# A change to a kernel

A Trainium2 kernel in Tile for eight cores. Each change is traced through the code before it is run; then its result is given, and at the end why.

## The inputs

From the reference program:

~~~python
kernel_name = 'mk_adaln_d2_jaxref_r8_d7e0b1'
~~~

The reference program's inputs, by name, type and shape, before any split over the cores:

~~~text
L0_attn_x: bfloat16 [1, 2048, 128]
L0_attn_W_q: bfloat16 [128, 128]
L0_attn_W_dkv: bfloat16 [128, 32]
L0_attn_W_uk: bfloat16 [32, 128]
L0_attn_W_uv: bfloat16 [32, 128]
L0_attn_W_o: bfloat16 [128, 128]
L0_attn_ln_gamma: bfloat16 [32]
L0_attn_ln_beta: bfloat16 [32]
L0_ffn_Wr: bfloat16 [8, 128]
L0_ffn_W1: bfloat16 [8, 128, 512]
L0_ffn_W2: bfloat16 [8, 512, 128]
L0_c: bfloat16 [1, 128]
L0_wmod: bfloat16 [128, 768]
L1_attn_Wq: bfloat16 [16, 8, 8]
L1_attn_Wk: bfloat16 [16, 8, 8]
L1_attn_Wv: bfloat16 [16, 8, 8]
L1_attn_Wo: bfloat16 [128, 128]
L1_ffn_gate_w: bfloat16 [8, 128]
L1_ffn_expert_gate: bfloat16 [8, 352, 128]
L1_ffn_expert_up: bfloat16 [8, 352, 128]
L1_ffn_expert_down: bfloat16 [8, 128, 352]
L1_ffn_shared_gate: bfloat16 [352, 128]
L1_ffn_shared_up: bfloat16 [352, 128]
L1_ffn_shared_down: bfloat16 [128, 352]
L1_c: bfloat16 [1, 128]
L1_wmod: bfloat16 [128, 768]
~~~

## The kernel

This version passes the check below. Parts that the changes do not touch are left out, as marked.

~~~python
import math
from contextlib import ExitStack, nullcontext
import numpy as np
import concourse.bass as bass
import concourse.tile as tile
from concourse import mybir
FP32 = mybir.dt.float32
FP16 = mybir.dt.float16
BF16 = mybir.dt.bfloat16
U32 = mybir.dt.uint32
I32 = mybir.dt.int32
AF = mybir.ActivationFunctionType
ALU = mybir.AluOpType
AX = mybir.AxisListType
T, D, H, HD, NC = 2048, 128, 16, 8, 8
Q = T // NC
EPS = 1e-5
GROUPS = [list(range(8))]
BIG = -30000.0
ALL = ("core_a", "core_b", "hbm")
def input_shard_spec():
    return {f"L1_ffn_expert_{n}": (ALL, None, None) for n in ("gate", "up", "down")}
def _tables():
# ... lines 24 to 28 left out
    for c in range(NC):
        pos = (8 * np.arange(Q) + c).astype(np.float32)
        for p in range(128):
            d = p % 16
            if d < 8:
                ang = (pos * inv[d % 4]).astype(np.float32)
                rope[c, p, 0] = np.cos(ang) * s4
                rope[c, p, 1] = np.sin(ang) * s4 * (-1.0 if d < 4 else 1.0)
        for k in range(128):
            r, i = k // 16, k % 16
            seg = i + (1 if r > c else 0)
            for g in range(4):
                amask[c, 32 * g + seg, k] = 1.0
        for p in range(128):
            col[c, p, (p // 16) % 2] = 1.0
            col[c, p, 4] = 1.0 if p % 16 == 8 else 0.0
        for c2 in range(NC):
            col[c, :, 8 + c2] = 1.0 if c2 < c else 0.0
            col[c, :, 16 + c2] = 0.0
    bmask = np.zeros((128, 2, 32), np.float16)
    for g in range(4):
        for r in range(17):
            for j in range(16):
                bmask[32 * g + r, 0, j] = BIG if r > j else 0.0
                bmask[32 * g + r, 1, j] = BIG
                bmask[32 * g + r, 1, 16 + j] = BIG if r > j else 0.0
    bd = np.zeros((128, 16), np.float32)
    for p in range(128):
        bd[p, p // 8] = 1.0
    thr = np.tile(512.0 * np.arange(9, dtype=np.float32)[None], (128, 1))
    iota8 = np.tile(np.arange(8, dtype=np.float32)[None], (128, 1))
# ... lines 60 to 62 left out
def kernel(tc, ins, outs):
# ... lines 64 to 71 left out
    V, S, G, PE = nc.vector, nc.scalar, nc.gpsimd, nc.tensor
    pid = nc.sync.partition_id()
    with ExitStack() as st:
        wp = st.enter_context(tc.tile_pool(name="w", bufs=1))
        sp = st.enter_context(tc.tile_pool(name="s", bufs=2))
        def wt(shape, dt, name):
            return wp.tile(shape, dt, name=name)
# ... lines 79 to 118 left out
        for j, pre in ((1, "expert"), (0, "shared")):
            for n in ("gate", "up", "down"):
                src = ins[f"L1_ffn_{pre}_{n}"]
                src = src[0] if j else src[:, :]
                if n == "down":
                    nc.sync.dma_start(out=rdn[:, j], in_=src)
                else:
                    nc.sync.dma_start(out=raw[n][0][:, j], in_=src[0:256, :].rearrange("(c p) d -> p c d", p=128))
                    nc.sync.dma_start(out=raw[n][1][:, j], in_=src[256:352, :])
# ... lines 128 to 144 left out
        def load_ffn0():
            G.tensor_copy(w1[0:1, 0, 0:1], kvf[0:1, 1, 0:1])
            G.tensor_copy(w1[0:1, 4, 0:1], kvf[0:1, 1, 0:1])
            for e in range(0, 8, 2):
                G.tensor_copy(w2[0:1, e, 0, 0:1], kvf[0:1, 1, 0:1])
            for hh in range(2):
                es = slice(4 * hh, 4 * hh + 4)
                nc.sync.dma_start(out=w1[:, es], in_=ins["L0_ffn_W1"][es].rearrange("e d f -> d e f"))
            for hh in range(4):
                es = slice(2 * hh, 2 * hh + 2)
                nc.sync.dma_start(out=w2[:, es], in_=ins["L0_ffn_W2"][es].rearrange("e (c p) d -> p e c d", p=128))
        econst = wt([128, 16], FP32, "econst")
        nhalf = wt([128, 2], FP32, "nhalf")
# ... lines 158 to 162 left out
        junk = wt([128, 2], FP32, "junk")
        bq = wt([128, 128], FP16, "bq")
        ones32 = wt([128, 128], FP32, "ones32")
        m16 = [wt([128, 2, 128], FP16, f"m16_{i}") for i in range(4)]
        vv = wt([128, 16, 16, 9], BF16, "vv")
        pts = [wt([128, 16, 2, Q], BF16, f"pt{i}") for i in range(2)]
        def padded(src, name):
            dst = wt([src.shape[0], 2, 2, 8, 16], BF16, name)
            G.memset(dst[:], 0.0)
            sv = src[:].rearrange("p (f h d) -> p f h d", f=2, h=8)
            G.tensor_copy(dst[:, 0, :, :, 0:8], sv)
            G.tensor_copy(dst[:, 1, :, :, 0:4], sv[:, :, :, 4:8])
            G.tensor_copy(dst[:, 1, :, :, 4:8], sv[:, :, :, 0:4])
            return dst
        def fills_a():
            for i in range(4):
                G.memset(m16[i][:], 0.0)
            G.memset(bq[:], 0.0)
            G.memset(ones32[:], 1.0)
        def fills_b():
            G.tensor_copy(bq[:, 0:16], bm[:, 0, 0:16])
            G.memset(vv[:, :, :, 8:9], 1.0)
            for i in range(2):
                for p in range(8):
                    lo = 128 * (p // 4)
                    if 32 * p > lo:
                        G.memset(pts[i][:, 2 * p : 2 * p + 2, :, lo : 32 * p], 0.0)
        def silu_a(l):
            c32 = sp.tile([128, 4], FP32, name=f"c32{l}")
            V.tensor_copy(c32[:, 0:1], cvec[:, l : l + 1])
            S.activation(c32[:, 1:2], c32[:, 0:1], AF.Exp, scale=-1.0)
            return c32
        def silu_b(l, c32):
            V.tensor_scalar(c32[:, 2:3], c32[:, 1:2], 1.0, None, ALU.add)
            V.reciprocal(c32[:, 3:4], c32[:, 2:3])
            cs = wt([128, 128], FP16, f"cs{l}")
            V.tensor_scalar(cs[:], c32[:, 0:1].to_broadcast([128, 128]), c32[:, 3:4], None, ALU.mult)
            return cs
        def mods_mm(l, cs, pool):
            ps = pool.tile([128, 512], FP32, name="ps_m", tag="misc")
            for j, k in enumerate((0, 1, 3, 4)):
                PE.matmul(ps[:, j : j + 1], wmod[l][:, 128 * k : 128 * k + 128], cs[:, 0:1], start=True, stop=True)
            return ps
        def mods(l, ps):
            mc = wt([128, 4], FP32, f"mc{l}")
            V.tensor_copy(mc[:], ps[:, 0:4])
            V.tensor_scalar(mc[:, 1:4:2], mc[:, 1:4:2], 1.0, None, ALU.add)
            return mc
        def gates_mm(l, cs, pool):
            ps = pool.tile([128, 512], FP32, name="ps_g", tag="misc")
            for j, k in enumerate((2, 5)):
                PE.matmul(ps[:, 128 + 128 * j : 256 + 128 * j], cs[:], wmod[l][:, 128 * k : 128 * k + 128], start=True, stop=True)
            graw = wt([128, 2, 128], FP32, f"graw{l}")
            S.activation(graw[:], ps[:, 128:384].rearrange("p (a b) -> p a b", a=2), AF.Copy)
            return graw
        def gates(l, graw):
            gr = wt([128, 2, 128], FP32, f"gr{l}")
            sg = sp.tile([128, 2, 128], FP32, name="sgn")
            G.tensor_scalar(sg[:], graw[:], 0.0, 2.0, ALU.is_ge, ALU.mult)
            G.tensor_scalar(sg[:], sg[:], -1.0, None, ALU.add)
            ng = sp.tile([128, 2, 128], FP32, name="nabs")
            G.tensor_tensor(ng[:], sg[:], graw[:], ALU.mult)
            G.tensor_scalar(ng[:], ng[:], 0.25, None, ALU.max)
            G.tensor_tensor(gr[:], sg[:], ng[:], ALU.mult)
            woa = wt([128, 128], FP16, f"woa{l}")
            G.tensor_tensor(woa[:], wo[l][:], gr[:, 0], ALU.mult)
            return gr, woa
        def norm(src, name, mid=None):
            n, f = src.shape[1], src.shape[2]
            bs = sp.tile([128, 2, 6], FP32, name="bs")
            mv = sp.tile([128, 2, 2], FP32, name="mv")
            for t in range(n):
                V.bn_stats(bs[:, t], src[:, t])
                V.bn_aggr(mv[:, t], bs[:, t])
            rs = sp.tile([128, 2], FP32, name="rs")
            G.tensor_scalar(rs[:], mv[:, :, 1], EPS, None, ALU.add)
            G.tensor_tensor(rs[:], rs[:], nhalf[:], ALU.pow)
            if mid is not None:
                mid()
            xn = sp.tile([128, n, f], FP32, name=name)
            for t in range(n):
                V.tensor_scalar(xn[:, t], src[:, t], mv[:, t, 0:1], rs[:, t : t + 1], ALU.subtract, ALU.mult)
            return xn
        def ht(xn, mc, j, pool, want32=False, tag1="misc", tag2="misc", hfirst=False, **kw):
            ps = [pool.tile([128, 512], FP32, name="ps_t0", tag=tag1, **(kw if tag1 == tag2 else {})), pool.tile([128, 512], FP32, name="ps_t1", tag=tag2, **kw)]
            h = sp.tile([128, Q], FP16, name="hT")
            h32 = sp.tile([128, Q], FP32, name="hT32") if want32 else None
            half = [slice(128 * t, 128 * t + 128) for t in range(2)]
            for t in range(2):
                PE.transpose(ps[t][:, 0:128], xn[:, t], idf)
            bias, scale = mc[:, j : j + 1], mc[:, j + 1 : j + 2]
            if hfirst:
                for out in (h, h32):
                    S.activation(out[:, half[0]], ps[0][:, 0:128], AF.Identity, bias=bias, scale=scale)
                    V.tensor_scalar(out[:, half[1]], ps[1][:, 0:128], scale, bias, ALU.mult, ALU.add)
            elif want32:
                for t in range(2):
                    S.activation(h[:, half[t]], ps[t][:, 0:128], AF.Identity, bias=bias, scale=scale)
                    V.tensor_scalar(h32[:, half[1 - t]], ps[1 - t][:, 0:128], scale, bias, ALU.mult, ALU.add)
            else:
                S.activation(h[:, half[0]], ps[0][:, 0:128], AF.Identity, bias=bias, scale=scale)
                V.tensor_scalar(h[:, half[1]], ps[1][:, 0:128], scale, bias, ALU.mult, ALU.add)
            return h, h32
        kv = wt([128, 3, 8, Q], FP16, "kv")
        kvf = kv[:].rearrange("p h r f -> p h (r f)")
        def perm(ap):
            return ap.rearrange("p (i b) -> p b i", b=16)
        def unp(ap):
            return ap.rearrange("p (b i) -> p b i", i=16)
        def gather(kmine, vmine):
            with tc.collective(replica_groups=GROUPS, shared_outs=[kv[:]], sems=3) as cc:
                srcs = (kmine[:, 0], vmine[:], kmine[:, 1])
                for sem, slot, src in zip(cc.sems, (0, 2, 1), srcs):
                    cc.remote_dma_broadcast_einops(kv[:, slot], src, remote_sem=sem, repeat="R p f -> S p R f")
                for sem, slot in zip(cc.sems, (0, 2, 1)):
                    cc.wait_inc(sem, 16, acquire=[kv[:, slot]])
        def heat(ps, n):
            for _ in range(n):
                PE.matmul(ps, idb, w1[:, 0, 0:256], start=True, stop=True, skip_group_check=True)
        def attention(qm, woa, xres, xname, sub=False, warm=None):
            with tc.tile_pool(name="ps_s", bufs=3 if sub else 6, space=bass.MemoryType.PSUM) as pss, tc.tile_pool(
                name="ps_a", bufs=1, space=bass.MemoryType.PSUM
            ) as psa:
                acc = psa.tile([128, 2, 16, 9], FP32, name="acc")
                groups = [(f, i, sd) for f in range(2) for sd in range(2) for i in range(2)]
                qe = {}
                def fill(f, sd, unit, q_ap):
                    if sub:
                        ps = pss.tile([128, 2, 512], FP32, name="S")
                        banks = [ps[:, g] for g in range(2)]
                    else:
                        banks = [pss.tile([128, 512], FP32, name="S")[:] for _ in range(2)]
                    views, heads, o = [], [], 0
                    for p in unit:
                        w0 = Q - 32 * p
                        heads.append([b[:, o : o + 2 * w0].rearrange("p (e w) -> p e w", e=2) for b in banks])
                        if sub:
                            views.append(ps[:, :, o : o + 2 * w0].rearrange("p g (e w) -> p g e w", e=2))
                        o += 2 * w0
                    def emit():
                        for k, p in enumerate(unit):
                            for e in range(2):
                                for g in range(2):
                                    rows = slice(64 * sd + 32 * g, 64 * sd + 32 * g + 32)
                                    PE.matmul(
                                        heads[k][g][:, e],
                                        kvf[rows, f, bass.ds(2 * p + e, 128, 16)],
                                        q_ap[rows, 32 * p : Q],
                                        start=(k == 0 and e == 0),
                                        stop=False,
                                        skip_group_check=True,
                                    )
                                yield
                        for k, p in enumerate(unit):
                            for g in range(2):
                                rows = slice(64 * sd + 32 * g, 64 * sd + 32 * g + 32)
                                PE.matmul(heads[k][g][:, :, 0:32], am[rows, :], bm[rows], start=False, stop=True, skip_group_check=True)
                            yield
                    return views if sub else heads, emit()
                def run(*gens):
                    live = list(gens)
                    while live:
                        live = [x for x in live if next(x, 0) is None]
                mxa = {}
                def mfill(n, unit):
                    f, i, sd = groups[n]
                    return fill(f, sd, unit, qm[:, f, i])
                def efill(n, unit):
                    f, i, sd = groups[n]
                    return fill(f, sd, unit, qe[n])
                def mstep(n, unit, views, via_act):
                    if unit[0] == 0:
                        mxa[n] = sp.tile([128, 2, 2, Q], FP16, name="mx")
                    heads = [(p, ps, g) for g in range(2) for p, ps in zip(unit, views)]
                    if via_act:
                        heads = [(p, ps, g) for p, ps in zip(unit, views) for g in range(2)]
                    for p, ps, g in heads:
                        a, ps = mxa[n][:, g, :, 32 * p : Q], ps[g]
                        if p == 0:
                            S.activation(a, ps, AF.Copy)
                            continue
                        if via_act and p < 5:
                            cp = sp.tile([128, 2, Q], FP16, name="mcp", bufs=6)
                            S.activation(cp[:, :, 32 * p : Q], ps, AF.Copy)
                            ps = cp[:, :, 32 * p : Q]
                        V.tensor_tensor(a, ps, a, ALU.max)
                mfs = {}
                def mf_a(n):
                    mfs[n] = mm = sp.tile([128, 2, Q], FP16, name="mm")
                    V.tensor_tensor(mm[:], mxa[n][:, :, 0], mxa[n][:, :, 1], ALU.max)
                def mf_b(n):
                    f, i, sd = groups[n]
                    mm = mfs[n]
                    tp = psa.tile([128, 2, 2, 128], FP16, name="tp")
                    for g in range(2):
                        for t in range(2):
                            PE.transpose(tp[:, t, g], mm[:, g, 128 * t : 128 * t + 128], id16[:])
                    V.tensor_reduce(
                        m16[2 * sd + i][:].rearrange("p t (g c) -> p t g c", g=4)[:, :, 2 * sd : 2 * sd + 2, 16 * i + 8], tp[:], AX.X, ALU.max, negate=True
                    )
                def mf_d(n):
                    f, i, sd = groups[n]
                    tq = psa.tile([128, 2, 2, 128], FP16, name="tp")
                    for t in range(2):
                        PE.transpose(tq[:, 0, t], m16[2 * sd + i][:, t], id16[:])
                    qe[n] = sp.tile([128, Q], FP16, name="qe", bufs=4)
                    V.tensor_tensor(qe[n][:].rearrange("p (t q) -> p t q", t=2), tq[:, 0], qm[:, f, i].rearrange("p (t q) -> p t q", t=2), ALU.add)
                def estep(n, unit, views):
                    sd = groups[n][2]
                    pt = pts[sd if sub else n % 2]
                    if sub:
                        for p, ps in zip(unit, views):
                            S.activation(pt[:, 2 * p : 2 * p + 2, :, 32 * p : Q].rearrange("p e g q -> p g e q"), ps, AF.Exp)
                        return
                    for g in range(2):
                        for p, ps in zip(unit, views):
                            S.activation(pt[:, 2 * p : 2 * p + 2, g, 32 * p : Q], ps[g], AF.Exp)
                def pvstep(n, p):
                    f, i, sd = groups[n]
                    pt = pts[sd if sub else n % 2]
                    for e in range(2):
                        b = 2 * p + e
                        for g in range(2):
                            h = 8 * f + 4 * sd + 2 * g + i
                            for t in range(2):
                                if t == 0 and b >= 8:
                                    continue
                                PE.matmul(
                                    acc[:, t, h],
                                    pt[:, b, g, 128 * t : 128 * t + 128],
                                    vv[:, b, h],
                                    start=(n == 0 and p == 0 and e == 0 and g == 0 and t == 0),
                                    stop=True,
                                    skip_group_check=True,
                                )
                def load_vv(bq):
                    if sub:
                        tp = pss.tile([128, 2, 512], FP32, name="S")[:].rearrange("p a b -> p (a b)").bitcast(FP16)
                    else:
                        tp = pss.tile([128, 512], FP32, name="S")[:].bitcast(FP16)
                    for bb in range(8):
                        PE.transpose(tp[:, 128 * bb : 128 * bb + 128], kvf[:, 2, bass.ds(8 * bq + bb, 128, 16)], id16[:])
                    src, out = tp[:, 0:1024].rearrange("p (b h d) -> p b h d", b=8, h=16), vv[:, 8 * bq : 8 * bq + 8, :, 0:8]
                    if sub:
                        V.tensor_copy(out, src)
                    else:
                        S.activation(out, src, AF.Copy)
                def mfirst(*ns):
                    f, _, sd = groups[ns[0]]
                    ps = pss.tile([128, 2, 512], FP32, name="S")
                    for k, n in enumerate(ns):
                        for t in range(2):
                            for g in range(2):
                                rows = slice(64 * sd + 32 * g, 64 * sd + 32 * g + 32)
                                PE.matmul(
                                    ps[:, g, 256 * k + 128 * t : 256 * k + 128 * t + 128],
                                    qm[rows, f, groups[n][1], 128 * t : 128 * t + 128],
                                    kvf[rows, f, bass.ds(0, 128, 16)],
                                    start=(k == 0 and t == 0),
                                    stop=(t == 1),
                                    skip_group_check=True,
                                )
                    for k, n in enumerate(ns):
                        for g in range(2):
                            rows = slice(64 * sd + 32 * g, 64 * sd + 32 * g + 32)
                            PE.matmul(ps[:, g, 256 * k : 256 * k + 128], bq[rows, :], am[rows, :], start=False, stop=True, skip_group_check=True)
                    for k, n in enumerate(ns):
                        i = groups[n][1]
                        V.tensor_reduce(
                            m16[2 * sd + i][:].rearrange("p t (g c) -> p g t c", g=4)[:, 2 * sd : 2 * sd + 2, :, 16 * i + 8],
                            ps[:, :, 256 * k : 256 * k + 256].rearrange("p g (t k) -> p g t k", t=2),
                            AX.X,
                            ALU.max,
                            negate=True,
                        )
                units = [(0,), (1, 7), (4,), (2, 6), (3, 5)]
                pairs = [[(4 * f + 2 * sd + i, u) for sd in range(2)] for f in range(2) for i in range(2) for u in units]
                def epairs(hooks):
                    for k in range(len(pairs) + 1):
                        if k < len(pairs):
                            fl = [efill(*x) for x in pairs[k]]
                            if k == 0:
                                for _, g in fl:
                                    run(g)
                            else:
                                run(*[g for _, g in fl])
                            for x, (views, _) in zip(pairs[k], fl):
                                estep(*x, views)
                        for fn, ns in hooks.get(k, ()):
                            fn(*ns)
                        if k:
                            for n, u in pairs[k - 1]:
                                for p in u:
                                    pvstep(n, p)
                if sub:
                    with tc.manual_schedule():
                        mfirst(0)
                        mfirst(2)
                        mf_d(0)
                        load_vv(0)
                        mf_d(2)
                        hooks = {1: [(load_vv, (1,))], 2: [(mfirst, (1,))], 3: [(mf_d, (1,)), (mfirst, (3,))], 4: [(mf_d, (3,))]}
                        for at, a, b in ((6, 4, 6), (11, 5, 7)):
                            hooks[at] = [(mfirst, (a,))]
                            hooks[at + 1] = [(mf_d, (a,))]
                            hooks[at + 2] = [(mfirst, (b,))]
                            hooks[at + 3] = [(mf_d, (b,))]
                        epairs(hooks)
                else:
                    lag = 10
                    seq = [(n, u) for n in range(8) for u in units]
                    hooks = {5 * n + k: [(fn, (n,))] for n in range(8) for k, fn in ((4, mf_a), (6, mf_b), (8, mf_d))}
                    with tc.manual_schedule():
                        for ms in range(len(seq) + lag + 1):
                            es = ms - lag
                            domv, doe = ms < len(seq), 0 <= es < len(seq)
                            fills = []
                            if domv:
                                fills.append(mfill(*seq[ms]))
                            if doe:
                                fills.append(efill(*seq[es]))
                            run(*[g for _, g in fills])
                            if domv:
                                mstep(*seq[ms], fills[0][0], ms < lag)
                            if doe:
                                estep(*seq[es], fills[-1][0])
                            for fn, ns in hooks.get(ms, ()):
                                fn(*ns)
                            if ms == lag - 1:
                                load_vv(0)
                                load_vv(1)
                            if es > 0:
                                n, u = seq[es - 1]
                                for p in u:
                                    pvstep(n, p)
                S.activation(junk[:, 0:1], pts[1][:, 10, 0, Q - 1 : Q], warm)
                with tc.manual_schedule():
                    def bank():
                        return pss.tile([128, 2, 512], FP32, name="S")[:, 0] if sub else pss.tile([128, 512], FP32, name="S")[:]
                    hs = bank()[:, 0:256]
                    if sub:
                        okv = sp.tile([128, 2, 2, 16], FP32, name="okv")
                        V.tensor_scalar(okv[:, 0], acc[:, :, :, 8], 1e30, None, ALU.is_le)
                        V.tensor_scalar(okv[:, 1], acc[:, :, :, 8], 1e-25, None, ALU.is_ge)
                        okr = sp.tile([128, 1], FP32, name="okr")
                        V.tensor_reduce(okr[:], okv[:].rearrange("p a t h -> p (a t h)"), AX.X, ALU.min)
                        okp = psa.tile([128, 2, 2, 128], FP16, name="tp")[:].rearrange("p a b c -> p (a b c)").bitcast(FP32)
                        PE.matmul(okp[0:1, 0:1], okr[:], ones32[:, 0:1], start=True, stop=True)
                        V.tensor_copy(okcnt[:], okp[0:1, 0:1])
                    li = sp.tile([128, 2, 16], FP32, name="li")
                    V.reciprocal(li[:], acc[:, :, :, 8])
                    o = sp.tile([128, 2, 16, 8], FP16, name="o")
                    for t in range(2):
                        V.tensor_tensor(o[:, t], acc[:, t, :, 0:8], li[:, t].unsqueeze(2).to_broadcast([128, 16, 8]), ALU.mult)
                    heat(hs, 5)
                    tp = psa.tile([128, 2, 2, 128], FP16, name="tp")
                    for t in range(2):
                        PE.transpose(tp[:, 0, t], o[:, t].rearrange("p h d -> p (h d)"), id16[:])
                    ot = sp.tile([128, 2, 128], FP16, name="ot")
                    V.tensor_copy(ot[:], tp[:, 0])
                    heat(hs, 2)
                    ps = bank()
                    for t in range(2):
                        PE.matmul(ps[:, 128 * t : 128 * t + 128], ot[:, t], woa[:], start=True, stop=True)
                    xo = wt([128, 2, D], FP32, xname)
                    V.tensor_tensor(xo[:], ps[:, 0:Q].rearrange("p (t d) -> p t d", t=2), xres[:], ALU.add)
                return xo
        def mask_q(qr, qm):
            for i in range(2):
                V.tensor_scalar(qm[:, :, i], qr[:], col[:, i : i + 1], None, ALU.mult)
        def top2(lg, name, then=None):
            mx = sp.tile([128, 2, 8], FP32, name="t2v")
            ix = sp.tile([128, 2, 8], U32, name="t2i")
            for t in range(2):
                V.max(mx[:, t], lg[:, t])
            if then is not None:
                then(mx)
            for t in range(2):
                V.max_index(ix[:, t], mx[:, t], lg[:, t])
            ixf = sp.tile([128, 2, 8], FP32, name="t2f")
            V.tensor_copy(ixf[:], ix[:])
            oh = sp.tile([128, 2, 2, 8], FP32, name=name)
            V.tensor_tensor(
                oh[:],
                iota8.unsqueeze(1).unsqueeze(1).to_broadcast([128, 2, 2, 8]),
                ixf[:].rearrange("p t k -> p k t")[:, 0:2].unsqueeze(3).to_broadcast([128, 2, 2, 8]),
                ALU.is_equal,
            )
            return oh, mx
        wsh = wt([128, 3, 384], FP16, "wsh")
        wmy = wt([128, 3, 384], FP16, "wmy")
        wex = wt([128, 8, 3, 384], FP16, "wex")
        def expert_weights(pw, j, dst):
            for k, n in enumerate(("gate", "up")):
                ra, rb = raw[n]
                ps = pw.tile([128, 1024], BF16, name="wtp", tag="wtp")
                for c in range(2):
                    PE.transpose(ps[:, 128 * c : 128 * c + 128], ra[:, j, c], idb)
                PE.transpose(ps[:, 256:352], rb[:, j], idb[0:96, 0:96])
                S.activation(dst[:, k, 0:352], ps[:, 0:352], AF.Copy)
            ps = pw.tile([128, 1024], BF16, name="wtp", tag="wtp")
            for c in range(3):
                w = 128 if c < 2 else 96
                PE.transpose(ps[0:w, 128 * c : 128 * c + 128], rdn[:, j, 128 * c : 128 * c + w], idb)
            S.activation(dst[:, 2, 0:256], ps[:, 0:256], AF.Copy)
            S.activation(dst[0:96, 2, 256:384], ps[0:96, 256:384], AF.Copy)
        def expert_gate(dst, gr):
            for c in range(3):
                w = 128 if c < 2 else 96
                v = dst[0:w, 2, 128 * c : 128 * c + 128]
                G.tensor_tensor(v, v, gr[0:w, 1], ALU.mult)
        with tc.tile_pool(name="pad", bufs=1, space=bass.MemoryType.PSUM) as pad, tc.tile_pool(
            name="ps0", bufs=2, space=bass.MemoryType.PSUM
        ) as p0, tc.manual_schedule():
            pad.tile([128, 4, 512], FP32, name="pad")
            fills_a()
            c32 = [silu_a(0)]
            for dst in (wsh, wmy):
                G.memset(dst[:, 0:2, 352:384], 0.0)
                G.memset(dst[96:128, 2, 256:384], 0.0)
            css, psm, graws = [], [], []
            def mid():
                css.append(silu_b(0, c32[0]))
                psm.append(mods_mm(0, css[0], p0))
                c32.append(silu_a(1))
                graws.append(gates_mm(0, css[0], p0))
            xn = norm(x[:], "xn", mid)
            V.tensor_copy(idb_t[:], idf)
            mc0 = mods(0, psm[0])
            wka = padded(wuk, "wka")
            h, _ = ht(xn, mc0, 0, p0)
            pl = p0.tile([128, 512], FP32, name="pl", tag="misc")
            for t in range(2):
                PE.matmul(pl[:, 32 * t : 32 * t + 32], h[:, 128 * t : 128 * t + 128], wdkv[:], start=True, stop=True)
            lat = sp.tile([128, 2, 32], FP32, name="lat")
            V.tensor_copy(lat[:], pl[:, 0:64].rearrange("p (t f) -> p t f", t=2))
            lng32 = sp.tile([32, 2], FP32, name="lng32")
            def mid2():
                V.tensor_copy(lng32[:], lng[:])
                css.append(silu_b(1, c32[1]))
            latn = norm(lat[:], "latn", mid2)
            wqa = padded(wq, "wqa")
            expert_weights(p0, 1, wmy)
            plt = p0.tile([128, 512], FP32, name="plt", tag="misc")
            for t in range(2):
                PE.transpose(plt[0:32, 128 * t : 128 * t + 128], latn[:, t], idf)
            latT = sp.tile([32, Q], FP16, name="latT")
            V.tensor_scalar(latT[:], plt[0:32, 0:Q], lng32[:, 0:1], lng32[:, 1:2], ALU.mult, ALU.add)
            def rope_proj(wa, src, f, out, addc):
                pk = p0.tile([128, 512], FP32, name="pk", tag="misc")
                for a in range(2):
                    PE.matmul(pk[:, Q * a : Q * a + Q], wa[:, a, f].rearrange("p h d -> p (h d)"), src[:], start=True, stop=True)
                t1 = sp.tile([128, 2, Q], FP32, name="rp1")
                V.tensor_tensor(t1[:], pk[:].rearrange("p (a q) -> p a q", a=2), rope[:], ALU.mult)
                if addc is None:
                    V.tensor_tensor(out, t1[:, 0], t1[:, 1], ALU.add)
                else:
                    V.scalar_tensor_tensor(perm(out), unp(t1[:, 0]), addc, unp(t1[:, 1]), ALU.add, ALU.add)
            kmine = wt([128, 2, Q], FP16, "kmine")
            vmine = wt([128, Q], FP16, "vmine")
            rope_proj(wka, latT, 0, kmine[:, 0], col[:, 4:5])
            pv = p0.tile([128, 512], FP32, name="pv", tag="misc")
            PE.matmul(pv[:, 0:Q], wuv[:], latT[:], start=True, stop=True)
            S.activation(perm(vmine[:]), unp(pv[:, 0:Q]), AF.Copy)
            rope_proj(wka, latT, 1, kmine[:, 1], col[:, 4:5])
            gather(kmine, vmine)
            qr = sp.tile([128, 2, Q], FP16, name="qr")
            qm = wt([128, 2, 2, Q], FP16, "qm")
            for f in range(2):
                rope_proj(wqa, h, f, qr[:, f], None)
                for i in range(2):
                    V.tensor_scalar(qm[:, f, i], qr[:, f], col[:, i : i + 1], None, ALU.mult)
            expert_weights(p0, 0, wsh)
            psm.append(mods_mm(1, css[1], p0))
            graw1 = gates_mm(1, css[1], p0)
            mc1 = mods(1, psm[1])
            fills_b()
            gr1, woa1 = gates(1, graw1)
            expert_gate(wmy, gr1)
            expert_gate(wsh, gr1)
            gr0, woa0 = gates(0, graws[0])
        w2g = wt([128, 8, 4, 128], FP16, "w2g")
        rT = wt([128, 2, 8], FP32, "rT")
        G.tensor_copy(rT[:], rt[:])
        rT0, rT1 = rT[:, 0], rT[:, 1]
        wbd = wt([128, 3, 2, 8, 16], BF16, "wbd")
        G.memset(wbd[:], 0.0)
        for j in range(3):
            for f in range(2):
                G.tensor_tensor(
                    wbd[:, j, f, :, 0:8],
                    wqkv1[:, j].unsqueeze(1).to_broadcast([128, 8, 8]),
                    bd[:, 8 * f : 8 * f + 8].unsqueeze(2).to_broadcast([128, 8, 8]),
                    ALU.mult,
                )
        with tc.collective(replica_groups=GROUPS, shared_outs=[wex[:]], sems=1) as cc:
            cc.remote_dma_broadcast_einops(wex[:], wmy[:], remote_sem=cc.sems[0], repeat="R p k f -> S p R k f")
            cc.wait_inc(cc.sems[0], 16, acquire=[wex[:]])
        load_ffn0()
        wvb = wt([128, 16, 8], BF16, "wvb")
        G.tensor_copy(wvb[:], wbd[:, 2, :, :, 0:8].rearrange("p f h d -> p (f h) d"))
        for e in range(8):
            G.tensor_tensor(w2g[:, e], w2[:, e], gr0[:, 1].unsqueeze(1).to_broadcast([128, 4, 128]), ALU.mult)
        x1 = attention(qm, woa0, x, "x1", warm=AF.Gelu)
        gT = {}
        with tc.tile_pool(name="ps1", bufs=1, space=bass.MemoryType.PSUM) as p1:
            oha = wt([128, 8, 2, 8], FP32, "oha")
            yps = [p1.tile([128, 2, 2, 128], FP32, name=f"yp{j}") for j in range(4)]
            hs = yps[3][:, 0].rearrange("p t d -> p (t d)")
            with tc.manual_schedule():
                xn = norm(x1[:], "xn")
# ... lines 674 to 676 left out
            wgt = sp.tile([128, 2, 2], FP32, name="wgt")
            acts = {}
            def l0_up(e):
                acts[e] = sp.tile([128, 4, Q], BF16, name="act0", bufs=3)
                for cpair in range(2):
                    hp = p1.tile([128, 512], FP32, name="hp", bufs=3)
                    for c2 in range(2):
                        c = 2 * cpair + c2
                        PE.matmul(hp[:, Q * c2 : Q * c2 + Q], w1[:, e, 128 * c : 128 * c + 128], h[:], start=True, stop=True)
                    S.activation(acts[e][:, 2 * cpair : 2 * cpair + 2], hp[:].rearrange("p (c q) -> p c q", c=2), AF.Gelu)
            def l0_down(e):
                for t in range(2):
                    for c in range(4):
                        PE.matmul(
                            yps[e // 2][:, e % 2, t],
                            acts[e][:, c, 128 * t : 128 * t + 128],
                            w2g[:, e, c],
                            start=(e % 2 == 0 and t == 0 and c == 0),
                            stop=(c == 3),
                            skip_group_check=True,
                        )
            def route():
                lgp = p1.tile([128, 512], FP32, name="lgp", tag="misc")
                for t in range(2):
                    PE.matmul(lgp[:, 8 * t : 8 * t + 8], h32[:, 128 * t : 128 * t + 128], rT0, start=True, stop=True)
                lg = sp.tile([128, 2, 8], FP32, name="lg")
                V.tensor_copy(lg[:], lgp[:, 0:16].rearrange("p (t e) -> p t e", t=2))
                oh, mx = top2(lg, "oh0")
                ohs = sp.tile([128, 2, 8], FP32, name="ohs")
# ... lines 706 to 714 left out
                dv = sp.tile([128, 2], FP32, name="dv")
                V.tensor_tensor(dv[:], mx[:, :, 1], mx[:, :, 0], ALU.subtract)
                G.tensor_tensor(dv[:], econst[:, 0:2], dv[:], ALU.pow)
                ds1 = sp.tile([128, 2], FP32, name="ds1")
# ... lines 719 to 722 left out
            def positions(oh):
                tot = sp.tile([128, 2, 8], FP32, name="tot")
                V.tensor_reduce(tot[:], oha[:].rearrange("p r t e -> p t e r"), AX.X, ALU.add)
                les = sp.tile([128, 8, 2, 8], FP32, name="les")
# ... lines 727 to 732 left out
                lsum = sp.tile([128, 2, 8], FP32, name="lsum")
                V.tensor_reduce(lsum[:], les[:].rearrange("p r t e -> p t e r"), AX.X, ALU.add)
                rk = p1.tile([128, 512], FP32, name="rk", tag="misc")
# ... lines 736 to 738 left out
                cn = sp.tile([128, 8, 2], FP32, name="cn")
                V.tensor_copy(cn[:], rk[:, 32:48].rearrange("p (t e) -> p e t", t=2))
                rp = sp.tile([128, 2, 8], FP32, name="rp")
                V.tensor_tensor(rp[:], rk[:, 0:16].rearrange("p (t e) -> p t e", t=2), lsum[:], ALU.add)
                sc = sp.tile([128, 8, 2], FP32, name="scn")
# ... lines 744 to 747 left out
                pm = sp.tile([128, 2, 2, 8], FP32, name="pm")
                V.tensor_tensor(pm[:], rp[:].unsqueeze(1).to_broadcast([128, 2, 2, 8]), oh[:], ALU.mult)
                pos = sp.tile([128, 4], FP32, name="pos")
                V.tensor_reduce(pos[:], pm[:].rearrange("p k t e -> p (k t) e"), AX.X, ALU.add)
                ge = sp.tile([128, 4, 9], FP32, name="ge")
# ... lines 753 to 755 left out
                dd = sp.tile([128, 2, 2, 8], FP32, name="dd")
# ... lines 757 to 759 left out
                cw = sp.tile([128, 2, 8], FP32, name="cw")
# ... lines 761 to 763 left out
            def l0_add(j, cw):
                for e in (2 * j, 2 * j + 1):
                    for t in range(2):
                        V.scalar_tensor_tensor(
                            x2[:, t], yps[j][:, e % 2, t], cw[:, t, e : e + 1], (x1 if e == 0 else x2)[:, t], ALU.mult, ALU.add
                        )
            with tc.manual_schedule():
# ... lines 771 to 785 left out
        with tc.tile_pool(name="ps2", bufs=2, space=bass.MemoryType.PSUM) as p2:
            xn = norm(x2[:], "xn")
            h, _ = ht(xn, mc1, 0, p2)
            pk = p2.tile([128, 512], FP32, name="pk1", tag="misc")
# ... lines 790 to 793 left out
            pv = p2.tile([128, 512], FP32, name="pv1", tag="misc")
# ... lines 795 to 797 left out
            pq = p2.tile([128, 512], FP32, name="pq1", tag="misc")
            for f in range(2):
                PE.matmul(pq[:, Q * f : Q * f + Q], wbd[:, 0, f].rearrange("p h d -> p (h d)"), h[:], start=True, stop=True)
            qr = sp.tile([128, 2, Q], FP16, name="qr")
            S.activation(qr[:], pq[:].rearrange("p (f q) -> p f q", f=2), AF.Copy, scale=8.0**-0.5)
            mask_q(qr, qm)
        fin = wt([128, 2, D], BF16, "fin")
        def tail(sub, xname):
            x3 = attention(qm, woa1, x2, xname, sub=sub, warm=AF.Silu)
            with tc.tile_pool(name="ps3", bufs=1, space=bass.MemoryType.PSUM) as p3:
                with tc.manual_schedule():
                    hs = p3.tile([128, 6, Q], FP32, name="gu", bufs=2)[:, 0]
# ... lines 810 to 813 left out
                lg = sp.tile([128, 2, 8], FP32, name="lg")
                cw = sp.tile([128, 2, 9], FP32, name="cw1")
                ex = sp.tile([128, 2, 8], FP32, name="ex")
                yacc = [None, None]
                acts, ups, sgs = {}, {}, {}
                def weights(e):
                    return wsh[:] if e == 0 else wex[:, e - 1]
                def l1_gate(e):
                    w = weights(e)
                    sgs[e] = sp.tile([128, 3, Q], BF16, name="sg1")
                    gu = p3.tile([128, 6, Q], FP32, name="gu", bufs=2)
                    gp, ups[e] = gu[:, 0:3], gu[:, 3:6]
                    up = ups[e]
                    for k, dst in ((0, gp), (1, up)):
                        for c in range(3):
                            PE.matmul(dst[:, c], w[:, k, 128 * c : 128 * c + 128], h[:], start=True, stop=True, skip_group_check=True)
                    S.activation(sgs[e][:], gp, AF.Silu)
                def l1_mul(e):
                    acts[e] = sp.tile([128, 3, Q], BF16, name="act1", bufs=4)
                    V.tensor_tensor(acts[e][:], ups[e], sgs[e][:], ALU.mult)
                yps = {}
                def l1_down(e):
                    w = weights(e)
                    yps[e] = [p3.tile([128, 512], FP32, name="yp1", bufs=2)[:, 0:128] for _ in range(2)]
# ... lines 838 to 847 left out
                def l1_add(e):
                    for t in range(2):
                        ny = fin[:, t] if e == 8 else sp.tile([128, 128], FP32, name=f"ya{t}")[:]
                        if e == 0:
                            V.tensor_tensor(ny, yps[e][t], x3[:, t], ALU.add)
                        elif t == 1 and e < 7:
                            sc = sp.tile([128, 128], FP32, name="ysc")
                            S.activation(sc[:], yps[e][t], AF.Copy, scale=cw[:, t, e : e + 1])
                            G.tensor_tensor(ny, sc[:], yacc[t], ALU.add)
                        else:
                            V.scalar_tensor_tensor(ny, yps[e][t], cw[:, t, e : e + 1], yacc[t], ALU.mult, ALU.add)
                        yacc[t] = ny
                def logits():
                    lgp = p3.tile([128, 512], FP32, name="lgp", tag="yp1", bufs=2)
                    for t in range(2):
                        PE.matmul(lgp[:, 8 * t : 8 * t + 8], h32[:, 128 * t : 128 * t + 128], rT1, start=True, stop=True)
                    return lgp
                def route_a(lgp):
                    V.tensor_copy(lg[:], lgp[:, 0:16].rearrange("p (t e) -> p t e", t=2))
                    th = sp.tile([128, 2, 8], FP32, name="th")
                    def exps(mx):
                        V.tensor_tensor(ex[:], lg[:], mx[:, :, 0:1].to_broadcast([128, 2, 8]), ALU.subtract)
                        S.activation(th[:], ex[:], AF.Tanh, scale=0.5)
                    oh, _ = top2(lg, "oh1", exps)
                    V.tensor_tensor(oh[:, 0], oh[:, 0], oh[:, 1], ALU.add)
                    return oh, th
                def route_b(oh, th):
                    num = sp.tile([128, 2, 8], FP32, name="num")
# ... lines 876 to 879 left out
                    sm = sp.tile([128, 2], FP32, name="sm")
                    V.tensor_tensor(num[:], oh[:, 0], ex[:], ALU.mult)
                    V.tensor_reduce(sm[:], ex[:], AX.X, ALU.add)
                    tw = sp.tile([128, 2], FP32, name="tw")
# ... lines 884 to 919 left out
~~~

## The check

Each version is built for the chip and then run in the instruction-level simulator with its race detector on. The run must end, and the outputs must be finite and agree with the reference within bounds. A version can fail by a data race, a semaphore race, a deadlock, NaN or inf, wrong values, a read of memory that it has not written, or a refusal by the build. The simulator fills memory that was never written with NaN and refuses most reads of bytes that still belong to an earlier tile. Tile gives a tile its slot at its first write; tiles of one tag take their slots in the order in which the code first writes them, while other ready work may be reordered; a deadlock over slots is found when the kernel is built.

## Change 1, to the kernel above

~~~diff
--- before.py
+++ after.py
@@ -339,7 +339,10 @@
                     for p, ps, g in heads:
                         a, ps = mxa[n][:, g, :, 32 * p : Q], ps[g]
                         if p == 0:
-                            S.activation(a, ps, AF.Copy)
+                            if via_act or g == 0:
+                                S.activation(a, ps, AF.Copy)
+                            else:
+                                V.tensor_copy(a, ps)
                             continue
                         if via_act and p < 5:
                             cp = sp.tile([128, 2, Q], FP16, name="mcp", bufs=6)
@@ -403,7 +406,7 @@
                     for bb in range(8):
                         PE.transpose(tp[:, 128 * bb : 128 * bb + 128], kvf[:, 2, bass.ds(8 * bq + bb, 128, 16)], id16[:])
                     src, out = tp[:, 0:1024].rearrange("p (b h d) -> p b h d", b=8, h=16), vv[:, 8 * bq : 8 * bq + 8, :, 0:8]
-                    if sub:
+                    if sub or bq:
                         V.tensor_copy(out, src)
                     else:
                         S.activation(out, src, AF.Copy)
@@ -473,6 +476,7 @@
                     seq = [(n, u) for n in range(8) for u in units]
                     hooks = {5 * n + k: [(fn, (n,))] for n in range(8) for k, fn in ((4, mf_a), (6, mf_b), (8, mf_d))}
                     with tc.manual_schedule():
+                        npv = 0
                         for ms in range(len(seq) + lag + 1):
                             es = ms - lag
                             domv, doe = ms < len(seq), 0 <= es < len(seq)
@@ -488,11 +492,13 @@
                                 estep(*seq[es], fills[-1][0])
                             for fn, ns in hooks.get(ms, ()):
                                 fn(*ns)
+                            if ms == lag - 4:
+                                load_vv(0)
                             if ms == lag - 1:
-                                load_vv(0)
                                 load_vv(1)
-                            if es > 0:
-                                n, u = seq[es - 1]
+                            while npv < min(es - 1 if doe else es + 2, len(seq)):
+                                n, u = seq[npv]
+                                npv += 1
                                 for p in u:
                                     pvstep(n, p)
                 S.activation(junk[:, 0:1], pts[1][:, 10, 0, Q - 1 : Q], warm)
~~~

### Trace

1. The hunks, in order.
- `mstep`: for `p == 0`, when `via_act` is false and `g == 1`, `S.activation(a, ps, AF.Copy)` becomes `V.tensor_copy(a, ps)`. It touches tag "mx" (SBUF, FP16) and a PSUM bank of tag "S".
- `load_vv`: for `bq == 1` the evacuation into `vv` moves to `V.tensor_copy` (PSUM bank of tag "S", viewed as FP16, into BF16 SBUF).
- `npv = 0` is added before the `ms` loop.
- `load_vv(0)` moves from `ms == lag - 1` (9) to `ms == lag - 4` (6); `load_vv(1)` stays at 9.
- `if es > 0: n, u = seq[es - 1]` becomes a `while` with the bound `min(es - 1 if doe else es + 2, len(seq))`. It touches `pts`, `vv` and the PSUM tile `acc`.

2. The `mstep` copy. Is the operand legal on its engine? `ps` is a float32 bank `[128, 2, 256]` viewed by `heads`, and `a` is an FP16 SBUF slice `[128, 2, 256]` of "mx". The Trainium skill's PSUM page lets VectorE read PSUM, and the narrow-write rule concerns only writes into PSUM, so an FP16 SBUF output is outside it. The two `g` values use two separate tiles: `banks = [pss.tile([128, 512], FP32, name="S")[:] for _ in range(2)]`. So ScalarE and VectorE read different banks. Later `V.tensor_tensor(a, ps, a, ALU.max)` reads the same `a`, and Tile tracks that dependency. Closed.

3. `load_vv(1)` on VectorE. The source is a 2 KiB bank viewed as 1024 FP16 values, and the destination is `vv[:, 8:16, :, 0:8]`. Both shapes are `[128, 8, 16, 8]`. The read is element-aligned. The PE transposes fill `tp[:, 0:1024]` completely, eight times 128 columns. Closed.

4. `load_vv(0)` at `ms = 6`. Can the slots of tag "S" deadlock? With `bufs=6`, a fill takes two banks. For `ms = 0..9`, `doe` is false, so each trip takes two banks through `mfill` and drains them in `mstep`. At `ms = 6`, the fills have taken tiles 0 to 13, and `load_vv(0)` takes tile 14, which has a slot at the latest once tile 8 is drained, by `mstep` at `ms = 4`. That `mstep` precedes it in the code. The trips at `ms = 7` and 8 take tiles 15 to 18, and the oldest they need is tile 12, drained in `mstep` at `ms = 6`. No wait points forward. Its data `kvf[:, 2, ...]` is acquired in `gather` by `cc.wait_inc(sem, 16, acquire=[kv[:, slot]])` for slot 2. The ones column of `vv` is set in `fills_b`. Closed.

5. The `while` bound, by hand, with `lag = 10`, `len(seq) = 8 * 5 = 40`, and `ms` from 0 to 50.
- `ms = 0`: `es = -10`, `doe` false, bound `es + 2 = -8`. Nothing.
- `ms = 8`: `es = -2`, `doe` false, bound 0. Nothing.
- `ms = 9`: `es = -1`, `doe = 0 <= -1 < 40` is false, bound `min(1, 40) = 1`. `npv = 0 < 1`, so `seq[0] = (0, (0,))` is consumed and `pvstep(0, 0)` is emitted.
- `ms = 10`: `es = 0`, `doe` true, bound -1. Nothing.
- `ms = 13`: `es = 3`, bound 2, `npv` goes from 1 to 2.
- `ms = 30`: `es = 20`, bound 19, consuming index 18.
- `ms = 49`: `es = 39`, bound 38, consuming index 37.
- `ms = 50`: `es = 40`, `doe` false, bound `min(42, 40) = 40`, consuming indices 38 and 39.
The `es + 2` arm is meant for the last trip, but it is also taken on the lead-in trips, and at `es = -1` it is positive. All 40 entries are consumed exactly once, but entry 0 comes at `ms = 9`.

6. Who writes what `pvstep(0, 0)` reads at `ms = 9`? It reads `pt[:, b, g, 128 * t : 128 * t + 128]` with `pt = pts[0]`, `b` in {0, 1}, `g` in {0, 1}. For `t == 1` and `t == 0` this covers `pts[0][:, 0:2, :, 0:256]`. Within `attention` the writer is `estep(0, (0,))`: `S.activation(pt[:, 2 * p : 2 * p + 2, g, 32 * p : Q], ps[g], AF.Exp)`. It is emitted only when `doe` is true, first at `ms = 10`, one trip later.

7. Does some earlier fill cover those bytes? `fills_b` runs `if 32 * p > lo: G.memset(pts[i][:, 2 * p : 2 * p + 2, :, lo : 32 * p], 0.0)`. For `p = 0`, `lo = 0` and `32 * p = 0`, so the condition is false. The memsets for p = 1, 2, 3 and 5, 6, 7 touch `b = 2..7` and `10..15` only. No printed line writes `b = 0, 1` of `pts[0]` before the first `attention` call. `pts` is allocated once, by `wt` in the pool "w" with `bufs=1` under its own names, and before the first call no attention has filled it. The first call, `x1 = attention(qm, woa0, x, "x1", warm=AF.Gelu)`, has `sub=False` and takes this path.

8. Could scheduling put `estep` first anyway? The loop is under `tc.manual_schedule()`, and dependencies follow the traced order: the matmul comes before the activation, so the later Exp is a write after a read. Tile would make it wait for the matmul, not the reverse. The access is therefore ordered, which excludes a data race; the order is simply wrong. The tile `pts[0]` already has its slot from the memsets, and nothing makes the read wait for a first write.

9. What the read returns. The simulator holds NaN in never-written bytes. The stationary operand of `PE.matmul(acc[:, t, h], pt[...], vv[:, b, h], start=...)` comes from them, so the read is of memory never written, and any value it let through would put NaN into `acc` columns for heads 0 and 2. Later additions cannot remove it, and entry 0 is never repeated.

10. The remaining place: does the longer lag overwrite `pts` early? Index `5n + k` is now consumed at `es = 5n + k + 2`, and `estep` of group `n + 2` writes the same `p` at `es = 5n + 10 + k`. Eight trips remain. Closed for the middle and last trips.

11. Weighing. The fault in steps 5 to 7 occurs on every schedule, in the first attention, on every core. The forecast is a read of never-written memory by the first PV matmul. The nearest alternative is that the same read is reported as NaN in its result.

Verdict before the run: it reads memory that it has not written, or goes out of bounds (chance of passing: 3 in 100).

### Result

The version read memory that it had not written, or went out of bounds.

~~~text
concourse.bass_interp.WorkerFailure: Worker process crashed during simulation: 1 (exit code 1), 2 (exit code 1), 3 (exit code 1), 4 (exit code 1), 5 (exit code 1), 6 (exit code 1), 8 (exit code 1)
Worker 1 raised RuntimeError: Attempt to read data for sbuf tensor pt0_176 (id: 44) accessed memory that's uninitialized
(The other workers' errors are in this exception's `raised`, and on stderr.)
~~~

## Trying a fix

Steps 5 to 7 found it: the message's `pt0_176` is `pts[0]`, read by `pvstep(0, 0)` at `ms = 9`, where `es + 2` is 1. A repair that keeps the bound `es - 1` in this loop also keeps the draining arm for `es` past the last entry; the bound's condition is the faulty line.

~~~diff
--- before.py
+++ after.py
@@ -497,5 +497,5 @@
                             if ms == lag - 1:
                                 load_vv(1)
-                            while npv < min(es - 1 if doe else es + 2, len(seq)):
+                            while npv < min(es - 1 if es < len(seq) else es + 2, len(seq)):
                                 n, u = seq[npv]
                                 npv += 1
~~~

For `es` from -10 to 1 the bound is at most 0, so the first PV step comes at `es = 2`, after its Exp at `es = 0`. Through `es = 39` the count reaches 38, and at `es = 40` the last two entries follow. Group `n + 2` rewrites its `pts` bytes eight trips later. The remaining risk is a fault in the moved `load_vv(0)` or the VectorE copies that the first one hid; slots and operands there look sound. Chance of passing: 94 in 100.

The patched version passed the check.

The run confirms that the new bound removes the refused read, and no second fault appeared in the simulator; the patched version was not run on a chip. The patch cures the fault: the consumer moves behind its writer, and no check is quieted. It adds no wait beyond the one of entry 0 for its own Exp, and gives up no part of the change. The moved `load_vv(0)` and the two VectorE copies passed only together with it, so none is proven alone.

## Why change 1 failed

The deciding rule comes from the code and the message: a read traced before the first writer of its bytes is not made to wait for it by Tile, and the simulator refuses most reads of bytes that were never written.

Before the change, `if es > 0` held every PV step back until one trip after its `estep`, on the lead-in trips as well.

A chip would be harmed: heads 0 and 2 would accumulate stale bytes in place of entry 0, which is never repeated (not run).

The trace in hindsight. Steps 5 to 7 decided it, and they hold.

Step 4 is false in "the oldest they need is tile 12": with six slots, tiles 15 to 18 have theirs at the latest once tiles 9 to 12 are drained, so 9 is the oldest and 12 the latest. Its conclusion stands for those trips, but it stops at `ms = 8`.

Step 10 is false as a general rule in "is now consumed at `es = 5n + k + 2`": in the failing version index 0 goes at `es = -1` and index 39 at `es = 40`, as step 5 itself counts. In the patched version only index 39 departs from the rule, and no later group overwrites its bytes.

The doubt between refusal and NaN is settled: the simulator refused the read. The pass of the patched version supports the conclusions of steps 2 to 4 in the simulator only.

To carry over. When a software-pipelined loop gets a new lag bound with a special case for the drain trips, evaluate it on the lead-in trips too: a flag false at both ends, as `doe` is, can release a consumer before its producer's first trip.
